# A change to a kernel

A Trainium2 kernel in Tile. Each change is traced through the code before it is run; then its result is given, and at the end why.

## The kernel

This version passes the check below.

~~~python
from contextlib import ExitStack
import concourse.bass as bass
import concourse.tile as tile
from concourse import mybir
from concourse._compat import with_exitstack
from concourse.masks import make_identity
F32 = mybir.dt.float32
BF16 = mybir.dt.bfloat16
I32 = mybir.dt.int32
AF = mybir.ActivationFunctionType
ALU = mybir.AluOpType
AX = mybir.AxisListType
PSUM = bass.MemoryType.PSUM
P = 128
N_HEAD = 16
HD = 16
STRIP = 32
PARTS = 128 // STRIP
GROUP = 4
NG = N_HEAD // GROUP
AUG = HD + 1
ROPE_BASE = 2500
LN_EPS = 1e-5
NEG = -1.0e30
CH = 512
TPC = CH // P
BLOCK = 16
QRING = 6
ORDERED = (
    mybir.EngineType.PE,
    mybir.EngineType.DVE,
    mybir.EngineType.Activation,
    mybir.EngineType.Pool,
)
MAGIC = 1.5 * 2.0**22
EXPONENT = 0x7F800000
NUDGE = 1.0 - 1.5 * 2.0**-23
@with_exitstack
def layer_kernel(
    ctx: ExitStack,
    tc: tile.TileContext,
    x: bass.AP,
    wq: bass.AP,
    bq: bass.AP,
    wk: bass.AP,
    bk: bass.AP,
    wv: bass.AP,
    bv: bass.AP,
    wo: bass.AP,
    bo: bass.AP,
    w_gate: bass.AP,
    w_up: bass.AP,
    w_down: bass.AP,
    rope: bass.AP,
    out: bass.AP,
):
    nc = tc.nc
    B, T, E = x.shape
    I = w_gate.shape[0]
    NT = T // P
    NC = T // CH
    KE = E // P
    KI = -(-I // P)
    IH = I // 2
    NBLK = E // P
    HEADS = N_HEAD // NBLK
    const = ctx.enter_context(tc.tile_pool(name="const", bufs=1))
    att = ctx.enter_context(tc.tile_pool(name="att", bufs=2))
    exps = ctx.enter_context(tc.tile_pool(name="exps", bufs=6))
    pre = ctx.enter_context(tc.tile_pool(name="pre", bufs=1))
    ffn = ctx.enter_context(tc.tile_pool(name="ffn", bufs=2))
    ps_s = ctx.enter_context(tc.tile_pool(name="ps_s", bufs=3, space=PSUM))
    ps_a = ctx.enter_context(tc.tile_pool(name="ps_a", bufs=1, space=PSUM))
    ps_m = ctx.enter_context(tc.tile_pool(name="ps_m", bufs=1, space=PSUM))
    ident = const.tile([P, P], F32, name="ident")
    make_identity(nc, ident)
    def triangle(name, sign):
        full = pre.tile([P, PARTS, P], F32, tag="xnT", name="tri")
        nc.gpsimd.memset(full, 0.0)
        for strip in range(PARTS):
            part = full[strip * STRIP : (strip + 1) * STRIP]
            nc.gpsimd.affine_select(
                out=part,
                in_=part,
                compare_op=ALU.is_ge,
                fill=NEG,
                base=0,
                pattern=[[-sign * STRIP, PARTS], [sign, P]],
                channel_multiplier=-sign,
            )
        t = const.tile([P, PARTS, P], BF16, name=name)
        nc.vector.tensor_copy(t, full)
        return t
    mask_q = triangle("mask_q", 1)
    mask_k = triangle("mask_k", -1)
    pick = const.tile([P, STRIP], BF16, name="pick")
    for strip in range(PARTS):
        rows = slice(strip * STRIP, (strip + 1) * STRIP)
        nc.vector.tensor_copy(pick[rows], ident[rows, rows])
    minus_half = const.tile([P, 1], F32, name="minus_half")
    nc.gpsimd.memset(minus_half, -0.5)
    mslots = []
    for n in range(2):
        t = const.tile([P, TPC, GROUP, STRIP], F32, name=f"mslots{n}")
        nc.gpsimd.memset(t, 0.0)
        mslots.append(t)
    qring = []
    for n in range(QRING):
        t = const.tile([P, CH], F32, name=f"qT{n}")
        nc.gpsimd.memset(t, 0.0)
        qring.append(t)
    bqk = const.tile([P, 2, NBLK], F32, name="bqk")
    brows = pre.tile([2 * NBLK, P], F32, tag="xn", name="brows", bufs=3)
    for i, vec in enumerate((bq, bk)):
        nc.scalar.dma_start(
            brows[i * NBLK : (i + 1) * NBLK], vec.rearrange("(n o) -> n o", n=NBLK)
        )
    bvb = const.tile([P, E], F32, name="bvb")
    bob = const.tile([P, E], F32, name="bob")
    nc.scalar.dma_start(bvb, bv.partition_broadcast(P))
    nc.scalar.dma_start(bob, bo.partition_broadcast(P))
    kTs, vs = {}, {}
    for c in range(NC):
        for blk in range(NBLK):
            v = const.tile([P, TPC * HEADS * AUG + HD], F32, name=f"v{c}_{blk}")
            vs[c, blk] = v
        for g in range(NG):
            kTs[c, g] = const.tile([P, CH], F32, name=f"kT{c}_{g}")
    wqkT = const.tile([P, KE, 2, E], F32, name="wqkT")
    wvT = const.tile([P, KE, E], F32, name="wvT")
    woT = const.tile([P, KE, E], F32, name="woT")
    wgT = const.tile([P, KE, I], F32, name="wgT")
    wuT = const.tile([P, KE, I], F32, name="wuT")
    wdT = const.tile([P, KI, E], F32, name="wdT")
    def small(cols, name):
        return ps_m.tile([P, CH], F32, tag="pm", name=name)[:, :cols]
    last = {}
    seen = 0
    def in_order():
        nonlocal seen
        made = nc.cur_bb.bb.instructions
        new = []
        for ins in reversed(made):
            if len(new) == len(made) - seen:
                break
            new.append(ins)
        for ins in reversed(new):
            if ins.engine not in ORDERED:
                continue
            if ins.engine in last:
                tc.add_manual_dep(
                    ins,
                    last[ins.engine],
                    mybir.DependencyInfo(
                        mybir.DependencyClass.NoSync, mybir.DependencyReason.DATA
                    ),
                    reason="order of tracing",
                )
            last[ins.engine] = ins.name
        seen = len(made)
    def deviation(pool, src):
        stats = pool.tile([P, 6], F32, tag="stats", name="stats")
        mv = pool.tile([P, 2], F32, tag="mv", name="mv")
        ve = pool.tile([P, 1], F32, tag="ve", name="ve")
        rstd = pool.tile([P, 1], F32, tag="rstd", name="rstd")
        nc.vector.bn_stats(stats, src)
        nc.vector.bn_aggr(mv, stats)
        nc.gpsimd.tensor_scalar(ve, mv[:, 1:2], LN_EPS, 1.0, ALU.add, ALU.mult)
        nc.gpsimd.tensor_tensor(rstd, ve, minus_half, ALU.pow)
        return mv, rstd
    def normed(dst, src, mv, rstd):
        nc.vector.tensor_scalar(dst, src, mv[:, 0:1], rstd, ALU.subtract, ALU.mult)
    def fp4(src, engine=nc.gpsimd, step_of=None):
        r, n = src.shape
        nb = n // BLOCK
        def blocks(t):
            return t.rearrange("p (n k) -> p n k", k=BLOCK)
        def spread(t):
            return t.unsqueeze(2).to_broadcast([r, nb, BLOCK])
        scale = ffn.tile([P, nb], F32, tag=f"scale{n}", name="scale")[:r]
        def scaled():
            inv = ffn.tile([P, nb], F32, tag=f"inv{n}", name="inv")[:r]
            nc.vector.tensor_reduce(
                scale, blocks(src), AX.X, ALU.max, apply_absolute_value=True
            )
            nc.vector.tensor_scalar(scale, scale, 1.0 / 6.0, 1e-12, ALU.mult, ALU.max)
            nc.vector.reciprocal(inv, scale)
            nc.gpsimd.tensor_scalar(inv, inv, NUDGE, 1.0, ALU.mult, ALU.mult)
            engine.tensor_tensor(blocks(src), blocks(src), spread(inv), ALU.mult)
        def rounded():
            if step_of:
                step = step_of("step")[:r, :n]
            else:
                step = ffn.tile([P, I], F32, tag="step", name="step", bufs=1)[:r, :n]
            nc.vector.tensor_scalar(
                step.bitcast(I32), src.bitcast(I32), EXPONENT, None, ALU.bitwise_and
            )
            nc.vector.tensor_scalar(step, step, 1.0, MAGIC, ALU.max, ALU.mult)
            engine.tensor_tensor(src, src, step, ALU.add)
            engine.tensor_tensor(src, src, step, ALU.subtract)
            engine.tensor_tensor(blocks(src), blocks(src), spread(scale), ALU.mult)
        return scaled, rounded
    def load_plain(w, tag, pool=pre, bufs=None):
        raw = pool.tile([P, KE, E], F32, tag=tag, name="wraw", bufs=bufs)
        nc.sync.dma_start(raw, w.rearrange("(r p) i -> p r i", p=P))
        return raw
    def transpose_plain(raw, put):
        pt = small(KE * E, "ptw").rearrange("p (k r o) -> p k r o", k=KE, r=KE)
        for k in range(KE):
            for r in range(KE):
                nc.tensor.transpose(pt[:, k, r, :], raw[:, r, k * P : (k + 1) * P], ident)
        put(pt.rearrange("p k r o -> p k (r o)"))
    def load_rounded(w, row, rows, col, cols, put):
        st = {}
        def load():
            raw = ffn.tile([P, E], F32, tag="xn", name="wr", bufs=2)[:rows, :cols]
            nc.sync.dma_start(raw, w[row : row + rows, col : col + cols])
            st["raw"] = raw
            st["scaled"], st["rounded"] = fp4(raw)
        def turn():
            pt = small(KE * P, "ptr").rearrange("p (k o) -> p k o", k=KE)
            for k in range(0, cols, P):
                n = min(P, cols - k)
                nc.tensor.transpose(
                    pt[:n, k // P, :rows], st["raw"][:, k : k + n], ident[:rows, :rows]
                )
            put(pt)
        return [
            (0, load),
            (3, lambda: st["scaled"]()),
            (2, lambda: st["rounded"]()),
            (4, turn),
        ]
    def weight_items():
        items = []
        for w, wT in ((w_gate, wgT), (w_up, wuT)):
            for row in range(0, I, P):
                rows = min(P, I - row)
                def put(pt, wT=wT, row=row, rows=rows):
                    nc.scalar.copy(wT[:, :, row : row + rows], pt[:, :, :rows])
                items.append(load_rounded(w, row, rows, 0, E, put))
        for row in range(0, E, P):
            for col in range(0, I, E):
                cols = min(E, I - col)
                def put(pt, row=row, col=col, cols=cols):
                    for k in range(0, cols, P):
                        n = min(P, cols - k)
                        nc.scalar.copy(
                            wdT[:n, (col + k) // P, row : row + P], pt[:n, k // P, :]
                        )
                items.append(load_rounded(w_down, row, P, col, cols, put))
        return items
    xnTs, qTs, maxima = {}, {}, {}
    groups = [(b, c, g) for b in range(B) for c in range(NC) for g in range(NG)]
    def norm_steps(b, c):
        st = {}
        def load(i):
            t = c * TPC + i
            if i == 0:
                xnTs[b, c] = pre.tile([P, KE, CH], F32, tag="xnT", name="xnT")
            st[i] = pre.tile([P, E], F32, tag="xn", name="xin", bufs=3)
            nc.sync.dma_start(st[i], x[b, t * P : (t + 1) * P, :])
        def spread(i):
            st[i] = st[i], *deviation(pre, st[i])
        def norm(i):
            st[i], *by = st[i]
            normed(st[i], st[i], *by)
        def turn(i):
            pt = small(KE * P, "ptx").rearrange("p (k o) -> p k o", k=KE)
            for k in range(KE):
                nc.tensor.transpose(pt[:, k, :], st[i][:, k * P : (k + 1) * P], ident)
            nc.scalar.copy(xnTs[b, c][:, :, i * P : (i + 1) * P], pt)
        steps = []
        for i in range(TPC + 3):
            for what, lag in ((turn, 3), (norm, 2), (spread, 1), (load, 0)):
                if 0 <= i - lag < TPC:
                    steps.append((1, lambda what=what, at=i - lag: what(at)))
        return steps
    def project_steps(b, c, blk):
        cols = slice(blk * P, (blk + 1) * P)
        st = {}
        def begin():
            if b == 0:
                nc.gpsimd.memset(vs[c, blk], 1.0)
                for g in range(2 * blk, 2 * blk + 2):
                    nc.gpsimd.memset(kTs[c, g], -1.0)
            st["cs"] = pre.tile([P, 2, CH], F32, tag="cs", name="cs")
            nc.sync.dma_start(
                st["cs"].rearrange("p s q -> p (s q)"),
                rope[:, c * 2 * CH : (c + 1) * 2 * CH],
            )
        def product(i):
            xnT = xnTs[b, c]
            pj = ps_s.tile([P, 2, CH], F32, tag="ps", name="pj")[:, 0, :]
            qb = pre.tile([P, CH], F32, tag="qb", name="qb")
            for k in range(KE):
                nc.tensor.matmul(
                    pj,
                    lhsT=wqkT[:, k, i, cols],
                    rhs=xnT[:, k, :],
                    start=(k == 0),
                    stop=(k == KE - 1),
                )
            nc.scalar.activation(qb, pj, AF.Identity, bias=bqk[:, i, blk : blk + 1])
            st["qb"] = qb
        def turned(i):
            t1 = pre.tile([P, CH], F32, tag="t1", name="t1", bufs=2)
            t2 = pre.tile([P, CH], F32, tag="t2", name="t2")
            nc.vector.stream_shuffle(t2, st["qb"], [n ^ (HD // 2) for n in range(32)])
            nc.gpsimd.tensor_tensor(t1, st["qb"], st["cs"][:, 0, :], ALU.mult)
            nc.gpsimd.tensor_tensor(t2, t2, st["cs"][:, 1, :], ALU.mult)
            nc.gpsimd.tensor_tensor(t1, t1, t2, ALU.add)
            st["turned"] = t1
        def laid_out(i):
            for g in range(2 * blk, 2 * blk + 2):
                if i == 0:
                    n = groups.index((b, c, g))
                    assert n < QRING or groups[n - QRING] in maxima
                    qTs[b, c, g] = qring[n % QRING]
                dst = kTs[c, g] if i else qTs[b, c, g]
                for s in range(GROUP):
                    at = HD * (GROUP * (g % 2) + s)
                    nc.sync.dma_start(
                        dst[STRIP * s : STRIP * s + HD], st["turned"][at : at + HD]
                    )
        def values():
            pv = small(CH, "pv").rearrange("p (i o) -> p i o", i=TPC)
            for i in range(TPC):
                for k in range(KE):
                    nc.tensor.matmul(
                        pv[:, i, :],
                        lhsT=xnTs[b, c][:, k, i * P : (i + 1) * P],
                        rhs=wvT[:, k, cols],
                        start=(k == 0),
                        stop=(k == KE - 1),
                    )
            nc.vector.tensor_tensor(
                vs[c, blk][:, : TPC * HEADS * AUG].rearrange(
                    "p (i h e) -> p i h e", i=TPC, e=AUG
                )[:, :, :, 1:],
                pv.rearrange("p i (h e) -> p i h e", e=HD),
                bvb[:, cols]
                .rearrange("p (h e) -> p h e", e=HD)
                .unsqueeze(1)
                .to_broadcast([P, TPC, HEADS, HD]),
                ALU.add,
            )
        return [
            (0, begin),
            (4, lambda: product(0)),
            (1.5, lambda: turned(0)),
            (4.5, lambda: laid_out(0)),
            (4, lambda: product(1)),
            (1.5, lambda: turned(1)),
            (4.5, lambda: laid_out(1)),
            (1, values),
        ]
    def strip(t, s, rows, *rest):
        return t[(slice(STRIP * s, STRIP * s + rows), *rest)]
    def masked(sc, d, col, mask):
        for u in range(PARTS):
            at = col + STRIP * u
            for h in range(2):
                nc.tensor.matmul(
                    sc[:, h, at : at + STRIP],
                    lhsT=strip(mask, 2 * d + h, STRIP, u),
                    rhs=strip(pick, 2 * d + h, STRIP),
                    start=False,
                    stop=(u == PARTS - 1),
                )
    half_used = 1
    def half_of(pair):
        nonlocal half_used
        half_used = pair.pop(pair.index(1 - half_used) if 1 - half_used in pair else 0)
        return half_used
    def max_steps(b, c, g):
        steps = []
        st = {}
        slots = mslots[g % 2]
        def one(i, kc, pair):
            qT = qTs[b, c, g]
            kT = kTs[kc, g]
            if kc == 0 and len(pair) == 2 and c:
                st["parts"] = att.tile([P, GROUP, NC], F32, tag="parts", name="parts", bufs=3)
            d = half_of(pair)
            heads = slice(2 * d, 2 * d + 2)
            cols = CH if kc < c else (i + 1) * P
            sc = ps_s.tile([P, 2, CH], F32, tag="ps", name="sc")
            for h in range(2):
                nc.tensor.matmul(
                    sc[:, h, :cols],
                    lhsT=strip(qT, 2 * d + h, HD, slice(i * P, (i + 1) * P)),
                    rhs=strip(kT, 2 * d + h, HD, slice(0, cols)),
                    start=True,
                    stop=(kc < c),
                )
            if kc == c:
                masked(sc, d, cols - P, mask_q)
            dst = st["parts"][:, heads, kc] if c else slots[:, i, heads, HD]
            nc.vector.tensor_reduce(dst, sc[:, :, :cols], AX.X, ALU.max)
            if c and kc == c and not pair:
                nc.vector.tensor_reduce(
                    slots[:, i, :, HD], st["parts"][:, :, : c + 1], AX.X, ALU.max
                )
        def turn():
            pt = small(CH, "ptm")
            nc.tensor.matmul(pt, lhsT=ident, rhs=qTs[b, c, g], start=True, stop=False)
            for i in range(TPC):
                nc.tensor.matmul(
                    pt[:, i * P : (i + 1) * P],
                    lhsT=slots[:, i].rearrange("p s d -> p (s d)"),
                    rhs=ident,
                    start=False,
                    stop=(i == TPC - 1),
                )
            qm = att.tile([P, CH], F32, tag="qm", name="qm", bufs=3)
            nc.scalar.copy(qm, pt)
            maxima[b, c, g] = qm
        for i in range(TPC):
            for kc in range(c + 1):
                pair = [0, 1]
                for _ in range(2):
                    steps.append(lambda i=i, kc=kc, pair=pair: one(i, kc, pair))
        return steps, turn
    rows = {}
    def value_steps(b, c, g):
        nk = TPC * (c + 1)
        st = {}
        def offset(j):
            return max(0, j - TPC * c) * P
        def score(j, pair):
            kT = kTs[j // TPC, g]
            qm = maxima[b, c, g]
            d = half_of(pair)
            off = offset(j)
            sc = ps_s.tile([P, 2, CH], F32, tag="ps", name="sx")
            ex = exps.tile([P, 2, CH], F32, tag="ex", name="ex")
            st[j, d] = ex
            jj = (j % TPC) * P
            for h in range(2):
                nc.tensor.matmul(
                    sc[:, h, off:],
                    lhsT=strip(kT, 2 * d + h, AUG, slice(jj, jj + P)),
                    rhs=strip(qm, 2 * d + h, AUG, slice(off, CH)),
                    start=True,
                    stop=(j < TPC * c),
                )
            if j >= TPC * c:
                masked(sc, d, off, mask_k)
            nc.scalar.activation(ex[:, :, off:], sc[:, :, off:], AF.Exp, scale=HD**-0.5)
        def weigh(j):
            if j == 0:
                st["av"] = ps_a.tile([P, CH], F32, tag="av", name="av")
            v = vs[j // TPC, g // 2]
            off = offset(j)
            for d in range(2):
                for h in range(2):
                    s = 2 * d + h
                    at = ((j % TPC) * HEADS + GROUP * (g % 2) + s) * AUG
                    nc.tensor.matmul(
                        st["av"][STRIP * s : STRIP * (s + 1), off:],
                        lhsT=v[:, at : at + STRIP],
                        rhs=st[j, d][:, h, off:],
                        start=(j == 0),
                        stop=(j == nk - 1),
                    )
        def close():
            st["avs"] = att.tile([P, CH], F32, tag="avs", name="avs", bufs=1)
            nc.scalar.copy(st["avs"], st["av"])
        def divide():
            pt = small(CH, "pty").rearrange("p (i s d) -> p i s d", i=TPC, s=GROUP)
            for i in range(TPC):
                nc.tensor.transpose(
                    pt[:, i].rearrange("p s d -> p (s d)"),
                    st["avs"][:, i * P : (i + 1) * P],
                    ident,
                )
            den = att.tile([P, TPC, GROUP, 1], F32, tag="den", name="den")
            nc.vector.reciprocal(den, pt[:, :, :, 0:1])
            if g == 0:
                rows[b, c] = att.tile([P, TPC, E], F32, tag="y", name="y")
            wide = GROUP * HD
            nc.vector.tensor_tensor(
                rows[b, c][:, :, g * wide : (g + 1) * wide].rearrange(
                    "p i (s d) -> p i s d", d=HD
                ),
                pt[:, :, :, 1:AUG],
                den.to_broadcast([P, TPC, GROUP, HD]),
                ALU.mult,
            )
        steps = []
        for j in range(nk):
            pair = [0, 1]
            for _ in range(2):
                steps.append((True, lambda j=j, pair=pair: score(j, pair)))
            if j:
                steps.append((False, lambda j=j: weigh(j - 1)))
        steps.append((False, lambda: weigh(nk - 1)))
        steps.append((False, close))
        return steps, divide
    def transposed(src, dst):
        n = src.shape[1]
        for k0 in range(0, n, CH):
            pt = small(CH, "pth").rearrange("p (k o) -> p k o", o=P)
            full = min(TPC, (n - k0) // P)
            rest = min(CH, n - k0) - full * P
            for k in range(full + (rest > 0)):
                m = P if k < full else rest
                at = k0 + k * P
                nc.tensor.transpose(pt[:m, k, :], src[:, at : at + m], ident)
            k1 = k0 // P
            nc.scalar.copy(dst[:, k1 : k1 + full, :], pt[:, :full, :])
            if rest:
                nc.scalar.copy(dst[:rest, k1 + full, :], pt[:rest, full, :])
    def ffn_steps(b, c, i, last=False):
        st = {}
        t = c * TPC + i
        own = None
        def token(slot, tag, bufs):
            nonlocal own
            if not last:
                return ffn.tile([P, E], F32, tag=tag, name=tag, bufs=bufs)
            if own is None:
                own = att.tile([P, TPC, E], F32, tag="own", name="own", bufs=TPC)
            return own[:, slot, :]
        def wide(tag):
            if not last:
                return ffn.tile([P, KI * P], F32, tag=tag, name=tag, bufs=1)
            return exps.tile([P, 2 * CH], F32, tag="ex", name=tag)[:, : KI * P]
        def load():
            st["x0"] = token(0, "x0", 1)
            nc.sync.dma_start(st["x0"], x[b, t * P : (t + 1) * P, :])
        def turn_attended():
            nc.gpsimd.tensor_tensor(st["x0"], st["x0"], bob, ALU.add)
            st["yT"] = token(1, "xT", 2).rearrange("p (k o) -> p k o", k=KE)
            transposed(rows[b, c][:, i, :], st["yT"])
        def attended():
            po = small(E, "po")
            for k in range(KE):
                nc.tensor.matmul(
                    po,
                    lhsT=st["yT"][:, k, :],
                    rhs=woT[:, k, :],
                    start=(k == 0),
                    stop=(k == KE - 1),
                )
            st["x1"] = token(2, "x1", 2)
            nc.vector.tensor_tensor(st["x1"], po, st["x0"], ALU.add)
            st["by"] = deviation(ffn, st["x1"])
        def scaled():
            st["xn"] = token(3, "xn", 2)
            normed(st["xn"], st["x1"], *st["by"])
            first, st["rounded"] = fp4(
                st["xn"], step_of=(lambda _: token(0, "x0", 1)) if last else None
            )
            first()
        def turn_normed():
            st["xrT"] = token(1, "xT", 2).rearrange("p (k o) -> p k o", k=KE)
            transposed(st["xn"], st["xrT"])
        def gated(wT, what):
            pg = ps_s.tile([P, 2, CH], F32, tag="ps", name="pg")
            for half in range(2):
                for k in range(KE):
                    nc.tensor.matmul(
                        pg[:, half, :IH],
                        lhsT=st["xrT"][:, k, :],
                        rhs=wT[:, k, half * IH : (half + 1) * IH],
                        start=(k == 0),
                        stop=(k == KE - 1),
                    )
            if what == "gate":
                st["h"] = wide("h")[:, :I].rearrange("p (a n) -> p a n", a=2)
                nc.scalar.activation(st["h"], pg[:, :, :IH], AF.Tanh, scale=0.5)
                nc.vector.scalar_tensor_tensor(
                    st["h"], st["h"], 1.0, pg[:, :, :IH], ALU.add, ALU.mult
                )
            else:
                nc.vector.scalar_tensor_tensor(
                    st["h"], pg[:, :, :IH], 0.5, st["h"], ALU.mult, ALU.mult
                )
        def scaled_gated():
            st["hf"] = st["h"].rearrange("p a n -> p (a n)")
            first, st["rounded"] = fp4(
                st["hf"], nc.vector if last else nc.gpsimd, wide if last else None
            )
            first()
        def turn_gated():
            st["hrT"] = wide("hrT").rearrange("p (k o) -> p k o", k=KI)
            transposed(st["hf"][:, :CH], st["hrT"])
        def turn_rest():
            transposed(st["hf"][:, CH:], st["hrT"][:, TPC:, :])
        def down():
            po = small(E, "pd")
            for k in range(KI):
                n = min(P, I - k * P)
                nc.tensor.matmul(
                    po,
                    lhsT=st["hrT"][:n, k, :],
                    rhs=wdT[:n, k, :],
                    start=(k == 0),
                    stop=(k == KI - 1),
                )
            nc.vector.tensor_tensor(st["x1"], po, st["x1"], ALU.add)
            nc.sync.dma_start(out[b, t * P : (t + 1) * P, :], st["x1"])
        return [
            (0, load),
            (3, turn_attended),
            (1.5, attended),
            (3, scaled),
            (2, lambda: st["rounded"]()),
            (4, turn_normed),
            (1.5, lambda: gated(wgT, "gate")),
            (2, lambda: gated(wuT, "up")),
            (2, scaled_gated),
            (3, lambda: st["rounded"]()),
            (6, turn_gated),
            (1, turn_rest),
            (1.5, down),
        ]
    order = [(b, c) for b in range(B) for c in range(NC)]
    slots = NG * len(order)
    def run(steps):
        for step in steps:
            step()
            in_order()
    def placed(steps, lo, hi):
        lags = [lag for lag, _ in steps]
        lags[0] = 0
        at, out = 0, []
        for lag, step in zip(lags, (step for _, step in steps)):
            at += lag
            out.append((lo + (hi - lo) * at / max(sum(lags), 1), step))
        return out
    def woven(ms, vs):
        ms = list(ms)
        count = sum(score for score, _ in vs)
        total, seen, out = len(ms), 0, []
        for score, step in vs:
            if not score:
                out.append([step])
                continue
            seen += 1
            n = len(ms) - (total - round(total * seen / count))
            out.append([step] + ms[:n])
            ms = ms[n:]
        out += [ms[n : n + 2] for n in range(0, len(ms), 2)]
        return [lambda fs=fs: [f() for f in fs] for fs in out]
    place = [0]
    for n in range(slots + 1):
        cost = 0.4 * (order[n // NG][1] + 1) if n < slots else 0
        if n:
            cost += 0.6 * (order[(n - 1) // NG][1] + 1)
        place.append(place[-1] + cost)
    main = []
    left, before, behind, divides, divided = [], [], [], [], []
    for n in range(slots + 1):
        now = []
        if n < slots:
            now, turn = max_steps(*order[n // NG], n % NG)
        late = 8 if n < slots else 0
        values = before[: len(before) - late]
        steps = woven(now[:4], behind) + left
        behind = before[len(before) - late :]
        rest = woven(now[4:], values)
        rest[3:3] = divides[n - 2 : n - 1] * (n > 1)
        steps += rest
        if n < slots:
            left = [turn]
            before, divide = value_steps(*order[n // NG], n % NG)
            divides.append(divide)
        else:
            steps.append(divides[-1])
        lo, hi = place[n : n + 2]
        for i, step in enumerate(steps):
            main.append((lo + (hi - lo) * i / len(steps), step))
            if step in divides:
                divided.append(main[-1][0])
    side = []
    done = 0.1
    for m in range(1, NBLK * len(order)):
        k, blk = divmod(m, NBLK)
        at, use = place[2 * m - 2], place[2 * m]
        lo = max(done, at + 0.3 * (place[2 * m - 1] - at))
        hi = use - 0.5
        if blk == 0:
            side += placed(norm_steps(*order[k]), done, lo)
        steps = project_steps(*order[k], blk)
        if order[k][1] == 0 and k:
            free = (place[2 * m - 1] + place[2 * m]) / 2
            side += placed(steps[:6], lo, free - 0.1)
            side += placed(steps[6:], free, free + 0.2)
        else:
            side += placed(steps, lo, hi)
        done = hi
    items = weight_items()
    share = 8.0 / (len(items) + 1)
    for i, steps in enumerate(items):
        side += placed(steps, i * share, (i + 1.9) * share)
    raw_o = []
    side.append((0.2, lambda: raw_o.append(load_plain(wo, "y", att))))
    side.append(
        (1.0, lambda: transpose_plain(raw_o[0], lambda pt: nc.scalar.copy(woT, pt)))
    )
    ready = [divided[NG * k + NG - 1] + 0.01 for k in range(len(order) - 1)]
    ready[0] = max(ready[0], 8.2)
    end = place[slots]
    at = 0
    for k in range(len(order) - 1):
        lo = max(at, ready[k])
        last_k = NC - 1 if k < NC - 1 else len(order) - 1
        until = ready[last_k] if k < NC - 1 else end
        at = lo + (until - lo) / (last_k - k)
        if NG * k + 10 < slots:
            at = min(at, lo + (place[NG * k + 10] - lo) / 0.85)
        share = (at - lo) / TPC
        for i in range(TPC):
            side += placed(
                ffn_steps(*order[k], i), lo + i * share, lo + (i + 1.25) * share
            )
    rest = [step for _, step in norm_steps(*order[0])]
    run([rest[0]])
    raw_q = load_plain(wq, "t1", bufs=2)
    run(rest[1:3])
    steps = [step for _, step in project_steps(*order[0], 0)]
    raw_k = load_plain(wk, "qb")
    run([steps[0]])
    raw_v = load_plain(wv, "t2")
    transpose_plain(raw_q, lambda pt: nc.scalar.copy(wqkT[:, :, 0, :], pt))
    pt = small(2 * NBLK, "ptb")
    nc.tensor.transpose(pt, brows, ident[: 2 * NBLK, : 2 * NBLK])
    nc.scalar.copy(bqk.rearrange("p a b -> p (a b)"), pt)
    run(rest[3:])
    transpose_plain(raw_k, lambda pt: nc.scalar.copy(wqkT[:, :, 1, :], pt))
    run([steps[1]])
    transpose_plain(raw_v, lambda pt: nc.scalar.copy(wvT, pt))
    run(steps[2:])
    run(step for _, step in sorted(main + side, key=lambda at: at[0]))
    tail = []
    at = [0, 0, 1.5, 5.5, 8, 11, 12, 14.5, 17.3, 20, 26.7, 27.2, 28.2]
    for i in range(TPC):
        for n, (_, step) in enumerate(ffn_steps(*order[-1], i, True)):
            tail.append((at[n] + i * (3.5 if n < 6 else 9.5), step))
    run(step for _, step in sorted(tail, key=lambda at: at[0]))
def rope_table(t):
    import numpy as np
    half = HD // 2
    theta = np.float32(ROPE_BASE) ** (
        np.float32(-2.0) * np.arange(half, dtype=np.float32) / np.float32(HD)
    )
    theta = np.concatenate([theta, theta]).astype(np.float32)
    angle = np.arange(1, t + 1, dtype=np.float32)[:, None] * theta[None, :]
    sign = np.where(np.arange(HD) < half, -1.0, 1.0).astype(np.float32)
    both = np.stack([np.cos(angle), np.sin(angle) * sign], axis=1).astype(np.float32)
    both = both.reshape(t // CH, CH, 2, HD).transpose(3, 0, 2, 1).reshape(HD, -1)
    return np.ascontiguousarray(np.tile(both, (P // HD, 1)))
_INS = [
    "L0_attn_x",
    "L0_attn_Wq",
    "L0_attn_bq",
    "L0_attn_Wk",
    "L0_attn_bk",
    "L0_attn_Wv",
    "L0_attn_bv",
    "L0_attn_Wo",
    "L0_attn_bo",
    "L0_ffn_w_gate",
    "L0_ffn_w_up",
    "L0_ffn_w_down",
]
def kernel(**inputs):
    import numpy as _np
    import concourse.bacc as _bacc
    import concourse.tile as _tile
    from concourse import mybir as _mybir
    from concourse.bass_utils import run_bass_kernel_spmd as _run
    nc = _bacc.Bacc("TRN2", target_bir_lowering=False, num_devices=1)
    given = {name: _np.ascontiguousarray(inputs[name]) for name in _INS}
    shape = given["L0_attn_x"].shape
    given["rope"] = rope_table(shape[1])
    arrays, args = {}, []
    for name, a in given.items():
        arrays[f"in_{name}_dram"] = a
        args.append(
            nc.dram_tensor(
                f"in_{name}_dram", a.shape, _mybir.dt.from_np(a.dtype), kind="ExternalInput"
            ).ap()
        )
    args.append(
        nc.dram_tensor("out_0_dram", shape, _mybir.dt.float32, kind="ExternalOutput").ap()
    )
    with _tile.TileContext(nc) as tc:
        layer_kernel(tc, *args)
    r = _run(nc, [arrays], core_ids=[0])
    return r.results[0]["out_0_dram"]
~~~

## The check

Each version is built for the chip and then run in the instruction-level simulator with its race detector on. The run must end, and the outputs must be finite and agree with the reference within bounds. A version can fail by a data race, a semaphore race, a deadlock, NaN or inf, wrong values, a read of memory that it has not written, or a refusal by the build. The simulator fills memory that was never written with NaN and refuses most reads of bytes that still belong to an earlier tile. Tile gives a tile its slot at its first write; tiles of one tag take their slots in the order in which the code first writes them, while other ready work may be reordered; a deadlock over slots is found when the kernel is built. The race detector takes semaphore waits and drains, with what follows from them, as order. Queue order serves between TensorE's matmuls and transposes, except in the row-tile case below; on another engine it does not order a compute instruction's write after an earlier compute instruction's read, whatever the distance. It also counts as data races, when nothing orders them, two engines on one PSUM bank and 32-partition quadrant, reads included; two matmuls from different row tiles of one tiling mode into one bank and quadrant; and two Pool instructions in which different Q7 cores both read or both write the same 16 partitions, the cores being counted from each operand's start partition. A wait on an engine's compute instruction covers its earlier compute instructions. Most reads of SBUF or PSUM bytes last written under another tensor's name are refused, padding included.

## Change 1, to the kernel above

~~~diff
--- before.py
+++ after.py
@@ -394,14 +394,16 @@
                     start=True,
                     stop=(kc < c),
                 )
-            if kc == c:
-                masked(sc, d, cols - P, mask_q)
-            dst = st["parts"][:, heads, kc] if c else slots[:, i, heads, HD]
-            nc.vector.tensor_reduce(dst, sc[:, :, :cols], AX.X, ALU.max)
-            if c and kc == c and not pair:
-                nc.vector.tensor_reduce(
-                    slots[:, i, :, HD], st["parts"][:, :, : c + 1], AX.X, ALU.max
-                )
+            def then():
+                if kc == c:
+                    masked(sc, d, cols - P, mask_q)
+                dst = st["parts"][:, heads, kc] if c else slots[:, i, heads, HD]
+                nc.vector.tensor_reduce(dst, sc[:, :, :cols], AX.X, ALU.max)
+                if c and kc == c and not pair:
+                    nc.vector.tensor_reduce(
+                        slots[:, i, :, HD], st["parts"][:, :, : c + 1], AX.X, ALU.max
+                    )
+            return then
         def turn():
             pt = small(CH, "ptm")
             nc.tensor.matmul(pt, lhsT=ident, rhs=qTs[b, c, g], start=True, stop=False)
@@ -445,9 +447,13 @@
                     start=True,
                     stop=(j < TPC * c),
                 )
-            if j >= TPC * c:
-                masked(sc, d, off, mask_k)
-            nc.scalar.activation(ex[:, :, off:], sc[:, :, off:], AF.Exp, scale=HD**-0.5)
+            def then():
+                if j >= TPC * c:
+                    masked(sc, d, off, mask_k)
+                nc.scalar.activation(
+                    ex[:, :, off:], sc[:, :, off:], AF.Exp, scale=HD**-0.5
+                )
+            return then
         def weigh(j):
             if j == 0:
                 st["av"] = ps_a.tile([P, CH], F32, tag="av", name="av")
@@ -644,7 +650,11 @@
             out.append([step] + ms[:n])
             ms = ms[n:]
         out += [ms[n : n + 2] for n in range(0, len(ms), 2)]
-        return [lambda fs=fs: [f() for f in fs] for fs in out]
+        def abreast(firsts):
+            for then in [first() for first in firsts]:
+                if then:
+                    then()
+        return [lambda firsts=firsts: abreast(firsts) for firsts in out]
     place = [0]
     for n in range(slots + 1):
         cost = 0.4 * (order[n // NG][1] + 1) if n < slots else 0
~~~

### Trace

1. Hunks.
- Hunk 1, `max_steps.one`: `masked`, the reduce into `dst` and the final reduce move into `then`. `half_of`, the `parts` and `sc` allocations and the score matmuls stay. Touches tag `ps` (3 slots of 2 banks), tag `parts` (3 slots), `slots`, and the late reads of `pair` and `st["parts"]`.
- Hunk 2, `value_steps.score`: `masked` and the Exp move into `then`. Touches `ps` and `ex` (6 slots).
- Hunk 3, `woven`: `abreast` calls every step of a group first, then every returned `then`.

2. What does a group hold? A non-score step is alone, `[step]`. `weigh` and `close` return None, so `if then` skips them. A score group is `[step] + ms[:n]`, and leftovers come in pairs. `turn` and `divide` are added outside `woven`.

3. Group sizes. `max_steps` has 4·(c+1)·2 steps. `value_steps` has nk=4(c+1) and the list S,S,(S,S,W)×(nk−1),W,close. The last 8 entries are S,W,S,S,W,W,close plus one before them. From the end: close, W, W, S, S, W, S, S, so `behind` has 4 scores against `now[:4]`, one each. `values` has 8(c'+1)−4 scores, c' being the previous group's chunk.
- Same chunk: total equals count, so n=1.
- c'=0, c=1: total 12, count 4, so n=3 and each group has 4 firsts.
- c'=1, c=2: 20 over 12, so n is 1 or 2.
- New batch: total 4, count larger, so n is 0 or 1.
- n=0 in the outer loop: both lists are empty, so pairs.

4. Does c=1 occur? T is an input and is not printed. The constants point to several chunks: `ready[0] = max(ready[0], 8.2)` needs `len(order)>1`, and `last_k = NC - 1 if k < NC - 1` and `order[k][1] == 0 and k` handle NC>1 and B>1. With NC≥2 the transition at outer n=4 always happens: group (0,1,0) follows (0,0,3). There `values` = 13−8 = 5 entries: the list for nk=4 is 2+9+2=13, and its first five are S,S,S,S,W(0), so count=4.

5. The weave at n=4, total=12. At seen=1, round(3)=3 and n=12−(12−3)=3. At seen=2, n=9−(12−6)=3. The same holds for seen 3 and 4. Each group is one `score` plus three `one`, which makes four `ps_s.tile(... tag="ps")` allocations in a pool with `bufs=3`.

6. Slots in that group, in traced order.
- PE: A (sx, 2 matmuls), B, C, D (sc, 2 matmuls each).
- Then `then` of A: j=0, c'=0, so `j >= TPC * c` holds and `masked(sc, d, off, mask_k)` emits 8 PE matmuls into A. The Exp reads A after those.
- Then the thens of B, C and D.
A takes a slot, B and C take the other two, and D's first matmul needs a release. A's release depends on all its accessors: its masked matmuls and the Exp.

7. Is A's masked work forced behind D? `run` calls `step(); in_order()` once per group lambda. `in_order` chains every new instruction with `tc.add_manual_dep(ins, last[ins.engine], ...)` for PE, DVE, Activation and Pool. A's masked matmuls are traced after D's matmuls, so they depend on D. A cannot be released before D gets a slot.

8. Can B or C free a slot instead? For c=1 the step list is i=0: kc0,kc0,kc1,kc1; i=1: kc0,kc0,kc1,kc1; and so on. `now[4:]` starts at i=1.
- Group 1: B=(1,0), C=(1,0), D=(1,1). B has kc<c, so no masking, and its only reader is the DVE reduce. That reduce is chained on DVE behind earlier DVE work only, since A's `then` has no DVE instruction. It runs after B's matmuls, B is released, and D gets the slot. No cycle here.
- Group 2: A=score(0, second half), masked. B=(1,1) is masked, so it sits behind D on PE. C=(2,0) is unmasked and D=(2,0). C's reduce is chained on DVE after B's reduces, `last[DVE]`. B's reduce waits on B's masked matmuls, which are chained after A's masked matmuls, which are chained after D's score matmuls.

9. The cycle in group 2: D's first write needs a `ps` slot, and A, B and C hold all three.
- A's release needs its masked matmuls, which follow D on PE.
- B's release needs its masked matmuls, which also follow D.
- C's release needs its reduce, which follows B's reduce on DVE and so follows D.
Nothing frees a slot. In the passing version each tile's readers were traced before the next tile's first write, so the chain never held more than it could release. `rest[3:3] = divides...` inserts after the third group and leaves group 2 intact. Side steps fall between groups. A deadlock over slots is found at build.

10. Python-level faults before scheduling? `then` reads `kc, c, d, cols, sc, heads, i, pair` from the enclosing call, all bound. `if step in divides` compares lambdas as before. `close` and `weigh` return None. Tracing completes.

11. Late read of `pair`: `c and kc == c and not pair`. With both halves of a pair in one group, both thens see an empty `pair`, and the first would reduce `parts[:, :, :c+1]` before the second half is written.
- n=4, `behind` groups: one `one` each, so the first half's `then` still sees one entry.
- Group 3: B=(2,1), C=(2,1) are both kc==c, so B's `then` reads two unwritten heads of `parts` column 1. That is an unwritten read, but only at run time.

12. Late read of `st["parts"]`. In group 2, C=(2,0) with `len(pair) == 2` allocates a new `parts` before B's `then` runs. B=(1,1) then writes its column into i=2's tile and does the final reduce over that tile's unwritten bytes. This is another run-time fault, behind the build.

13. Earlier groups, c=0. Groups have two firsts, two `ps` slots, and `dst` in `slots`. With c=0 the final reduce is skipped. Both halves write different tiles. Within a tile, h=0 and h=1 use separate banks `sc[:, h]`, and the score matmul and the masked matmuls of bank h share row strip `2*d+h`. Those groups are sound. For `ex`, the allocation order of first writes is unchanged: one Exp per group.

14. Weighing. The stale `parts` and early-reduce reads (steps 11, 12) would fail in simulation as unwritten reads, but the slot cycle of steps 8–9 holds on every schedule and is met at build, before any run. It rests on NC≥2, which the kernel's constants indicate but the printed lines do not fix. The forecast is a deadlock over the `ps` slots.

Verdict before the run: it deadlocks (chance of passing: 3 in 100).

### Result

The version deadlocked.

~~~text
DeadlockException: Deadlock detected!
Tile x0_3020 (needed by I-3021, InstDMACopy from kernel.py::538) is waiting for a slot of tag 'x0' (without tag= or offset=, a tile's tag is its name) of pool 'ffn' (bufs=1); all of that tag's slots are held by x0_2523.
Tile xin_2264 (needed by I-2265, InstDMACopy from kernel.py::262) is waiting for a slot of tag 'xn' of pool 'pre' (bufs=3); all of that tag's slots are held by xin_2066, xin_2120, xin_2192.
Tile cs_2380 (needed by I-2381, InstDMACopy from kernel.py::288) is waiting for a slot of tag 'cs' (without tag= or offset=, a tile's tag is its name) of pool 'pre' (bufs=1); all of that tag's slots are held by cs_1484.
Tile wr_1708 (needed by I-1709, InstDMACopy from kernel.py::217) is waiting for a slot of tag 'xn' of pool 'ffn' (bufs=2); all of that tag's slots are held by wr_1472, wr_1514.
Tile sc_1573 (needed by I-1574, InstMatmult from kernel.py::390) is waiting for a slot of tag 'ps' of pool 'ps_s' (bufs=3); all of that tag's slots are held by sc_1566, sc_1570, sx_1562.
If the tiles on a line above must be live at the same time, raise bufs= for their tag or give some of them another tag.
  line 801, in kernel: with _tile.TileContext(nc) as tc:
~~~

## Trying a fix

Step 9 found it: I-1574 is D's first score matmul into sc_1573, while A, B and C are the holders sx_1562, sc_1566 and sc_1570. A repair must bound the open `ps` tiles below three and bind the late reads of steps 11 and 12.

~~~diff
--- before.py
+++ after.py
@@ -385,4 +385,5 @@
             d = half_of(pair)
             heads = slice(2 * d, 2 * d + 2)
+            parts, final = st.get("parts"), not pair
             cols = CH if kc < c else (i + 1) * P
             sc = ps_s.tile([P, 2, CH], F32, tag="ps", name="sc")
@@ -398,9 +399,9 @@
                 if kc == c:
                     masked(sc, d, cols - P, mask_q)
-                dst = st["parts"][:, heads, kc] if c else slots[:, i, heads, HD]
+                dst = parts[:, heads, kc] if c else slots[:, i, heads, HD]
                 nc.vector.tensor_reduce(dst, sc[:, :, :cols], AX.X, ALU.max)
-                if c and kc == c and not pair:
+                if c and kc == c and final:
                     nc.vector.tensor_reduce(
-                        slots[:, i, :, HD], st["parts"][:, :, : c + 1], AX.X, ALU.max
+                        slots[:, i, :, HD], parts[:, :, : c + 1], AX.X, ALU.max
                     )
             return then
@@ -652,7 +653,8 @@
         out += [ms[n : n + 2] for n in range(0, len(ms), 2)]
         def abreast(firsts):
-            for then in [first() for first in firsts]:
-                if then:
-                    then()
+            for n in range(0, len(firsts), 2):
+                for then in [first() for first in firsts[n : n + 2]]:
+                    if then:
+                        then()
         return [lambda firsts=firsts: abreast(firsts) for firsts in out]
     place = [0]
~~~

At most two `ps` tiles are open before their readers are traced, so every slot a new tile needs is released by earlier work, with three slots available. The bound `parts` and `final` keep each reduce on its own tile and only after the second half, also where a pair ends beside the next row's first step. No space is added. The remaining risk is a hidden race or another slot order among the interleaved side steps, which looks small. Chance of passing: 90 in 100.

The patched version passed the check.

The run confirms that the deadlock is gone and that no hidden fault stops the check; the patched version was not run on a chip. The patch cures the fault and gives up groups of three or four abreast. The "below three" above the patch is too strict: three open tiles also fit three slots, and a fourth can be opened where one holder can finish without it, as in the first group of step 8. The `parts` and `final` hunks were not tested alone. `woven` could cap its groups instead.

## Why change 1 failed

The rule comes from the message and the code: a slot is freed only after its tile's last access, and `in_order` holds PE and DVE to traced order. When all three slots are held, a new `ps` tile can therefore be opened only if some holder's remaining accesses do not follow the new tile's first write, on their own engine or through another. In the second group of step 8 no holder met this. A group that opens no more `ps` tiles than there are slots does not meet the problem. Before the change, each tile's mask and reader were traced before the next `ps` tile, which protected these lines.

On a chip. The build stops while the instructions are being ordered, so no program exists and nothing reaches a chip.

The trace in hindsight. Steps 8 and 9 decided it: step 8 cleared the first four-tile group, where an unmasked reduce frees a slot, and step 9 closed the cycle in the second through both the PE and the DVE chain.

Step 4 rested on an inference, NC≥2, since T is not printed. The message settles it: one `sx` and two `sc` tiles hold `ps` while a third `sc` waits, and with c=0 alone a group has two firsts.

The unwritten reads of steps 11 and 12 were not run. In the group of step 11 the fault of step 12 also applies: D=(3,0) replaces `st["parts"]` first, so column 0 is unwritten as well. The patched version still meets such pairs, (2,1),(3,0) and (3,1),(3,1), and binds `parts` and `final` early for them.

To carry over. When a change defers a tile's remaining writes and reads behind later allocations of the same tag, and the code chains each engine in traced order, count the tiles open in the largest group against `bufs`, including groups at uneven ratios such as a chunk boundary. Where the count is larger, look for a holder that can finish before the new tile's first write; if there is none, the build deadlocks. Also check each mutable name that the deferred closure reads later than before.
